# A change to a kernel

A Trainium2 kernel in raw Bass. Each change is traced through the code before it is run; then its result is given, and at the end why.

## The inputs

From the reference program:

~~~python
kernel_name = 'mk_gnn_preln_d1_gnn_r8_fca230'
_drawn_inputs = setup_inputs
def setup_inputs(seed: int=0):
    np.random.seed(seed)
    _w = jnp.asarray
    def _rec_inputs():
        import jax
        import jax.numpy as jnp
        _gk = jax.random.key(seed)
        x = -0.000202 + 1 * jax.random.normal(jax.random.fold_in(_gk, 1), (6250, 64), jnp.float32)
        _s = jax.random.randint(jax.random.fold_in(_gk, 2), (100000,), 0, 6250, jnp.int32)
        _d = jax.random.randint(jax.random.fold_in(_gk, 3), (100000,), 0, 6250, jnp.int32)
        _loop = jnp.arange(6250, dtype=jnp.int32)
        src = jnp.concatenate([_s, _d, _loop])
        dst = jnp.concatenate([_d, _s, _loop])
        _o = jnp.argsort(dst, stable=True)
        src = src[_o]
        dst = dst[_o]
        edge_attr_64 = -5.16925e-05 + 1.00005 * jax.random.normal(jax.random.fold_in(_gk, 11), (206250, 64), jnp.float32)
        return (x, src, dst, edge_attr_64)
    x, src, dst, edge_attr_64 = _rec_inputs()
    def _L0_gnn_setup():
        import jax, jax.numpy as jnp
        import numpy as np
        N_NODES = 12500
        N_EDGES = 200000
        D = 64
        key = jax.random.key(seed)
        ks = jax.random.split(key, 7)
        x = jax.random.normal(ks[0], (N_NODES, D), dtype=jnp.float32)
        edge_index = jax.random.randint(ks[1], (2, N_EDGES), 0, N_NODES, dtype=jnp.int64)
        edge_attr = jax.random.normal(ks[2], (N_EDGES, D), dtype=jnp.float32)
        s = 1.0 / np.sqrt(D)
        W1 = jax.random.normal(ks[3], (D, D), dtype=jnp.float32) * s
        b1 = jnp.zeros((D,), dtype=jnp.float32)
        W2 = jax.random.normal(ks[4], (D, D), dtype=jnp.float32) * s
        b2 = jnp.zeros((D,), dtype=jnp.float32)
        return {'x': x, 'edge_index': edge_index, 'edge_attr': edge_attr, 'W1': W1, 'b1': b1, 'W2': W2, 'b2': b2}
    _L0_gnn_all = _L0_gnn_setup()
    _L0_gnn_in = {k: v for k, v in _L0_gnn_all.items() if k in ('W1', 'b1', 'W2', 'b2')}
    del _L0_gnn_all
    return {'x': x, 'src': src, 'dst': dst, 'edge_attr_64': edge_attr_64, 'L0_gnn_W1': _L0_gnn_in['W1'], 'L0_gnn_b1': _L0_gnn_in['b1'], 'L0_gnn_W2': _L0_gnn_in['W2'], 'L0_gnn_b2': _L0_gnn_in['b2']}
def setup_inputs(seed=0):
    import zlib
    import numpy as np
    out = dict(_drawn_inputs(seed))
    spreads = {'L0_gnn_b1': (0.0, 0.8), 'L0_gnn_b2': (0.0, 0.8)}
    factors = {}
    for name, (base, spread) in spreads.items():
        noise = np.random.default_rng([zlib.crc32(name.encode()), seed]).standard_normal(out[name].shape)
        drawn = base * np.exp(spread * noise) if base else spread * noise
        out[name] = jnp.asarray(drawn.astype(out[name].dtype))
    for name, factor in factors.items():
        out[name] = (out[name] * factor).astype(out[name].dtype)
    return out
~~~

## The kernel

This version passes the check below. Parts that the changes do not touch are left out, as marked.

~~~python
from contextlib import ExitStack
import numpy as np
import concourse.bass as bass
from concourse import mybir
from concourse.alu_op_type import AluOpType as ALU
ACT = mybir.ActivationFunctionType
F32 = mybir.dt.float32
I32 = mybir.dt.int32
AX_X = mybir.AxisListType.X
P = 128
D = 64
EPS = 1e-5
N_NODES = 6250
N_EDGES = 206250
NODES_PER_PART = -(-N_NODES // P)
NODES_PAD = NODES_PER_PART * P
GROUP = 7
N_GROUPS = NODES_PER_PART // GROUP
assert N_GROUPS * GROUP == NODES_PER_PART
TILES_PER_CHUNK = 13
CHUNK = TILES_PER_CHUNK * P
N_CHUNKS = -(-N_EDGES // CHUNK)
EDGES_PAD = N_CHUNKS * CHUNK
SLOTS = 4
TURNS = N_CHUNKS // SLOTS
assert TURNS * SLOTS == N_CHUNKS
WIN = 64
AGG_COLS = NODES_PAD + WIN
N_BLOCKS = NODES_PAD // WIN
BANK = 512
TURN_ROWS = (4, GROUP - 4)
FIRST_HALF = 4
POOL_CENTRES = (1, 3, 5)
# ... lines 34 to 46 stand in the diff
F16 = mybir.dt.float16
BF16 = mybir.dt.bfloat16
# ... lines 49 to 68 stand in the diff
    key_table = nc.dram_tensor("key_table", [P, P * PE_MAX], F16, kind="Internal").ap()
    with ExitStack() as ctx:
        def sb(name, shape, dt=F32):
            return ctx.enter_context(nc.sbuf_tensor(name, shape, dt))
        def sem(name):
            return ctx.enter_context(nc.semaphore(name))
        xh = sb("xh", [P, 2 * NODES_PER_PART, D])
        x_a = xh[:, 0:NODES_PER_PART, :]
# ... lines 77 to 83 stand in the diff
        row_sum = sb("row_sum", [P, NODES_PER_PART])
        row_mean = sb("row_mean", [P, NODES_PER_PART])
# ... lines 86 to 92 left out
        iota_i = sb("iota_i", [P, P], I32)
        iota_p = sb("iota_p", [P, 1], I32)
        iota_f = sb("iota_f", [P, P])
        iota_pf = sb("iota_pf", [P, 1])
        ident = sb("ident", [P, P])
        ones_col = sb("ones_col", [P, 1])
        dst_i = sb("dst_i", [P, N_CHUNKS, TILES_PER_CHUNK], I32)
        dst_f = sb("dst_f", [P, N_CHUNKS, TILES_PER_CHUNK])
        base_i = sb("base_i", [P, N_CHUNKS], I32)
        base_f = sb("base_f", [P, N_CHUNKS])
        rel = sb("rel", [P, N_CHUNKS, TILES_PER_CHUNK])
# ... lines 104 to 106 left out
        outside = sb("outside", [P, 1])
        outside_i = sb("outside_i", [1, 1], I32)
        idx = [sb(f"idx{u}", [P, TILES_PER_CHUNK], I32) for u in range(SLOTS)]
        edge = [sb(f"edge{u}", [P, TILES_PER_CHUNK, D]) for u in range(SLOTS)]
        gath = [sb(f"gath{u}", [P, TILES_PER_CHUNK, D]) for u in range(SLOTS)]
# ... lines 112 to 117 left out
        cand_mask = sb("cand_mask", [P, N_CHUNKS * PE_MAX, CAND])
        key_iota_i = sb("key_iota_i", [P, KEY_BLOCKS], I32)
        key_iota = sb("key_iota", [P, KEY_BLOCKS])
        table_hi = sb("table_hi", [P, KEY_BLOCKS, D, CAND], F16)
        table_lo = sb("table_lo", [P, KEY_BLOCKS, D, CAND], F16)
        key = [sb(f"key{u}", [P, P * PE_MAX], F16) for u in range(SLOTS)]
        keyhot = [sb(f"keyhot{i}", [P, KEY_BLOCKS, P * PE_MAX], F16) for i in range(2)]
        quot_k = [keyhot[0][:, 2 * i:2 * i + 2, :].rearrange("p a e -> p (a e)").bitcast(F32) for i in range(2)]
        scratch = x_sq[:, :, :].rearrange("p j d -> p (j d)")[:, 0:4 * N_CHUNKS * PE_MAX]
        src_cf, quot_c0, quot_c1, cand = [
            scratch[:, i * N_CHUNKS * PE_MAX:(i + 1) * N_CHUNKS * PE_MAX].rearrange("p (c r) -> p c r", r=PE_MAX)
            for i in range(4)]
# ... lines 130 to 153 stand in the diff
        dve_step = sem("dve_step")
        centred = sem("centred")
        squared = sem("squared")
        summed_sq = sem("summed_sq")
        std_ready = sem("std_ready")
        h_ready = sem("h_ready")
        h_stored = sem("h_stored")
        turned = sem("turned")
        turned_copied = sem("turned_copied")
        outside_ready = sem("outside_ready")
        outside_counted = sem("outside_counted")
        flag_ready = sem("flag_ready")
# ... lines 166 to 168 left out
        table_made = sem("table_made")
        key_loaded = [sem(f"key_loaded{u}") for u in range(SLOTS)]
        keyhot_ready = sem("keyhot_ready")
        cands_ready = sem("cands_ready")
        masked = sem("masked")
        selected = sem("selected")
        idx_loaded = [sem(f"idx_loaded{u}") for u in range(SLOTS)]
        edge_loaded = [sem(f"edge_loaded{u}") for u in range(SLOTS)]
        gathered = [sem(f"gathered{u}") for u in range(SLOTS)]
        slot_taken = sem("slot_taken")
        summed = sem("summed")
# ... lines 180 to 185 left out
        accumulated = sem("accumulated")
# ... lines 187 to 200 left out
        layer1_done = sem("layer1_done")
        z1_ready = sem("z1_ready")
        layer2_done = sem("layer2_done")
        out_ready = sem("out_ready")
        out_stored = sem("out_stored")
        again_layer1 = sem("again_layer1")
        again_z1 = sem("again_z1")
        again_layer2 = sem("again_layer2")
        again_out = sem("again_out")
        again_stored = sem("again_stored")
        def gather_rows(u, tiles, signal):
            for r in range(tiles):
                nc.gpsimd.indirect_dma_start(
                    out=gath[u][:, r, :], out_offset=None, in_=h_table,
                    in_offset=bass.IndirectOffsetOnAxis(ap=idx[u][:, r:r + 1], axis=0),
                ).then_inc(signal, 16)
        def first(t):
            return isinstance(t, int) and t == 0
# ... lines 219 to 225 stand in the diff
                for upper in (True, False) if r < last_tile else (False, True):
                    if upper:
                        last = nc.tensor.matmul(bank[:, 0:WIN], msg[u][:, r, :, :].rearrange("p h d -> p (h d)"),
# ... lines 229 to 232 left out
            last.then_inc(signal, 1)
# ... lines 234 to 248 left out
        def first_layer(n, k, bank, done, last_read):
            if last_read is not None:
                nc.tensor.wait_ge(*last_read)
            nc.tensor.matmul(bank[0:D, 0:STEP_COLS], w1_sb[:, :], agg[:, k * STEP_COLS:(k + 1) * STEP_COLS],
# ... lines 253 to 259 stand in the diff
            if last_read is not None:
                nc.tensor.wait_ge(*last_read)
            for i in range(GROUP):
                nodes = z1[:, 2 * (g % 2):2 * (g % 2) + 2, :].rearrange("p k n -> p (k n)")[:, i * P:(i + 1) * P]
                last = nc.tensor.matmul(bank[:, i * D:(i + 1) * D], nodes, w2_sb[:, :],
                                        start=True, stop=True)
            last.then_inc(done, 1)
        def add_residual(n, g, bank, done, ready):
            nc.vector.wait_ge(done, n + 1)
            nc.vector.tensor_tensor(out_sb[:, group_rows(g), :], x_b[:, group_rows(g), :],
                                    bank[:, 0:GROUP * D].rearrange("p (j d) -> p j d", d=D),
                                    ALU.add).then_inc(ready, 1)
        block = ctx.enter_context(nc.Block())
        @block.sync
        def _(sp):
# ... lines 275 to 281 left out
            for u in range(SLOTS):
                sp.dma_start(key[u][:, :], key_table[u].partition_broadcast(P)).then_inc(key_loaded[u], 16)
            for g in range(N_GROUPS):
                sp.wait_ge(h_ready, g + 1)
                sp.dma_start(h_store[:, g, :], h_a[:, group_rows(g), :].rearrange("p b d -> p (b d)")
                             ).then_inc(h_stored, 16)
            for u in range(SLOTS):
                sp.dma_start(edge[u][:, :, :], edges_t[u]).then_inc(edge_loaded[u], 16)
# ... lines 290 to 308 stand in the diff
            sp.wait_ge(flag_ready, 1)
            flag = sp.value_load(outside_i[0:1, 0:1], min_val=0, max_val=P)
            with sp.If(flag > 0):
                with sp.Fori(0, N_CHUNKS) as c:
                    sp.wait_ge(g_free, c + 1)
                    sp.dma_start(idx[0][:, :], src_t[bass.ds(c, 1)].rearrange("c p r -> (c p) r")).then_inc(g_idx_loaded, 16)
                    sp.dma_start(edge[0][:, :, :], edges_t[bass.ds(c, 1)].rearrange("c p r d -> (c p) r d")).then_inc(g_edge_loaded, 16)
                for g in range(EARLY_GROUPS):
                    sp.wait_ge(again_out, g + 1)
                    sp.dma_start(out[:, group_rows(g), :], out_sb[:, group_rows(g), :]).then_inc(again_stored, 16)
                sp.wait_ge(again_stored, 16 * EARLY_GROUPS)
            sp.wait_ge(out_ready, N_GROUPS)
            sp.dma_start(out[:, group_rows(EARLY_GROUPS), :], out_sb[:, group_rows(EARLY_GROUPS), :]
                         ).then_inc(out_stored, 16)
            sp.wait_ge(out_stored, 16 * N_GROUPS)
        @block.gpsimd
        def _(pool):
# ... lines 326 to 344 stand in the diff
                with pool.Fori(0, N_CHUNKS) as c:
                    pool.wait_ge(g_free, c + 1)
                    pool.wait_ge(g_idx_loaded, c * 16 + 16)
                    pool.sem_inc(slot_taken, 1)
                    gather_rows(0, TILES_PER_CHUNK, g_gathered)
        @block.scalar
        def _(act):
# ... lines 352 to 359 left out
            for g in range(N_GROUPS):
                if g in POOL_CENTRES:
                    act.wait_ge(centred_by_pool, POOL_CENTRES.index(g) + 1)
                else:
                    act.wait_ge(centred, g + 1 - sum(k < g for k in POOL_CENTRES))
                nc.scalar.activation(x_sq[:, group_rows(g), :], x_a[:, group_rows(g), :], ACT.Square
                                     ).then_inc(squared, 1)
            for groups in (range(FIRST_HALF), range(FIRST_HALF, N_GROUPS)):
                j = slice(groups[0] * GROUP, (groups[-1] + 1) * GROUP)
# ... lines 369 to 404 stand in the diff
                with act.Fori(0, N_CHUNKS) as c:
                    act.wait_ge(g_summed, c + 1)
                    top_part(0).then_inc(g_top, 1)
                    act.wait_ge(g_rest, c + 1)
# ... lines 409 to 417 stand in the diff
            def then(ins):
                steps[0] += 1
                ins.then_inc(dve_step, 1)
# ... lines 421 to 432 stand in the diff
                                        ALU.mult).then_inc(mean_ready, 1)
# ... lines 434 to 436 left out
            for g in range(N_GROUPS):
                dve.wait_ge(x_loaded[g], 16)
                nc.vector.tensor_reduce(row_sum[:, group_rows(g)], x_a[:, group_rows(g), :], AX_X,
                                        ALU.add).then_inc(dve_sums, 1)
# ... lines 441 to 447 left out
            for half, groups in enumerate((range(FIRST_HALF), range(FIRST_HALF, N_GROUPS))):
# ... lines 449 to 451 left out
                for g in groups:
                    dve.wait_ge(squared, g + 1)
                    nc.vector.scalar_tensor_tensor(
# ... lines 455 to 486 stand in the diff
                then(nc.vector.scalar_tensor_tensor(out=cand[:, :, :], in0=quot_c0[:, :, :], scalar=-float(CAND),
                                                    in1=src_cf[:, :, :], op0=ALU.mult, op1=ALU.add))
            def outside_edges():
                then(nc.vector.tensor_reduce(rel_max[:, :], rel[:, :, :], mybir.AxisListType.XY, ALU.max))
                then(nc.vector.tensor_reduce(rel_min[:, :], rel[:, :, :], mybir.AxisListType.XY, ALU.min))
                then(nc.vector.tensor_reduce(early_base[:, :], base_f[:, EARLY_CHUNK:], AX_X, ALU.min))
                then(nc.vector.tensor_scalar(low[:, :], rel_min[:, :], 0.0, None, ALU.is_lt))
                then(nc.vector.scalar_tensor_tensor(out=outside_0[:, :], in0=rel_max[:, :], scalar=float(WIN),
                                                    in1=low[:, :], op0=ALU.is_ge, op1=ALU.max))
# ... lines 496 to 525 stand in the diff
                                        .to_broadcast([P, TILES_PER_CHUNK, WIN]),
# ... lines 527 to 534 stand in the diff
                                        ALU.add).then_inc(summed, 1)
# ... lines 536 to 543 left out
            def accumulate(t, u):
# ... lines 545 to 547 left out
                if u > 0 or not first(t):
# ... lines 549 to 558 stand in the diff
                    sum_edges(*back(t, u, 1))
                if since >= 2:
# ... lines 561 to 606 stand in the diff
            for u in range(1, SLOTS):
                accumulate(TURNS - 1, u)
            dve.wait_ge(accumulated, N_CHUNKS)
            dve.wait_ge(flag_ready, 1)
            flag = dve.value_load(outside_i[0:1, 0:1], min_val=0, max_val=P)
            with dve.If(flag > 0):
                dve.wait_ge(out_stored, 16 * EARLY_GROUPS)
# ... lines 614 to 624 left out
                with dve.Fori(0, N_CHUNKS) as c:
# ... lines 626 to 636 left out
                    with dve.Fori(0, N_BLOCKS) as b:
# ... lines 638 to 646 left out
                        nc.vector.tensor_tensor(agg[:, bass.ds(b * WIN, WIN)], agg[:, bass.ds(b * WIN, WIN)],
                                                ps[0][:, 0:WIN], ALU.add).then_inc(g_accumulated, 1)
                        dve.wait_ge(g_accumulated, done + 1)
# ... lines 650 to 653 left out
        def _(pe):
# ... lines 655 to 660 stand in the diff
                        for i in range(n):
# ... lines 662 to 681 stand in the diff
                    last.then_inc(cands_ready, 1)
            def scatter_chunk(t, u):
                c = t * SLOTS + u
                pe.wait_ge(onehot_ready, c + 1)
                if u >= 2 or not first(t):
# ... lines 687 to 694 stand in the diff
            candidates(0, 3)
            scatter_chunk(0, 0)
            with pe.Fori(1, EARLY_TURNS[0]) as t:
# ... lines 698 to 723 stand in the diff
            pe.wait_ge(accumulated, N_CHUNKS)
            with pe.If(flag > 0):
                with pe.Fori(0, N_CHUNKS) as c:
                    pe.wait_ge(g_msg, c + 1)
                    pe.sem_inc(g_begun, 1)
                    with pe.Fori(0, N_BLOCKS) as b:
# ... lines 730 to 751 stand in the diff
    x = np.asarray(x)
# ... lines 753 to 762 left out
    arrays = {
# ... lines 764 to 770 left out
        "edges_t": edges.reshape(N_CHUNKS, TILES_PER_CHUNK, P, D).transpose(0, 2, 1, 3),
# ... lines 772 to 778 stand in the diff
    args = [nc.dram_tensor(name, a.shape, mybir.dt.from_np(a.dtype), kind="ExternalInput").ap()
# ... lines 780 to 784 left out
~~~

## The check

Each version is built for the chip and then run in the instruction-level simulator with its race detector on. The run must end, and the outputs must be finite and agree with the reference within bounds. A version can fail by a data race, a semaphore race, a deadlock, NaN or inf, wrong values, a read of memory that it has not written, or a refusal by the build. The simulator fills memory that was never written with NaN and refuses most reads of bytes that still belong to an earlier tile.

## Change 1, to the kernel above

~~~diff
--- before.py
+++ after.py
@@ -34,13 +34,15 @@
 STEP_COLS = GROUP * P // 2
 EARLY_GROUPS = N_GROUPS - 1
 EARLY_NODES = EARLY_GROUPS * GROUP * P
-EARLY_CHUNK = -(-EARLY_NODES * N_EDGES // (N_NODES * CHUNK)) + 3
+EARLY_CHUNK = -(-EARLY_NODES * N_EDGES // (N_NODES * CHUNK)) + 4
 EARLY_TURNS = range(28, TURNS)
 assert SLOTS * EARLY_TURNS[0] <= EARLY_CHUNK + 2
 PE_TILES = (3, 4, 3, 4)
+PE_FIRST = (2, 2, 3, 4)
+PE_LAST = ((3, 3, 3, 3), (3, 2, 3, 2), (3, 2, 3, 3))
 PE_MAX = max(PE_TILES)
 PE_TURN = sum(PE_TILES)
-PE_BEFORE = [sum(PE_TILES[:u]) for u in range(SLOTS + 1)]
+assert PE_FIRST[-1] == PE_TILES[-1] and PE_MAX == max(*PE_FIRST, *PE_LAST[0], *PE_LAST[1], *PE_LAST[2])
 CAND = GROUP
 KEY_BLOCKS = N_GROUPS
 CAND_BANKS = 4
@@ -49,20 +51,44 @@
 SCALE = 2048.0
 assert D ** 0.5 * SCALE < 65504
 ROUND = 1.5 * 2.0 ** 23
-def pool_tiles(u):
-    return TILES_PER_CHUNK - PE_TILES[u]
-def last_use(pos):
-    same = [q for q in range(pos) if q % CAND_BANKS == pos % CAND_BANKS]
+def pe_tiles(t, u):
+    if isinstance(t, int):
+        return PE_FIRST[u] if t == 0 else PE_LAST[t - EARLY_TURNS[0]][u] if t in EARLY_TURNS else PE_TILES[u]
+    return PE_TILES[u]
+def pool_tiles(t, u):
+    return TILES_PER_CHUNK - pe_tiles(t, u)
+def pe_before(t, u, i=0):
+    if isinstance(t, int):
+        return sum(pe_tiles(c // SLOTS, c % SLOTS) for c in range(t * SLOTS + u)) + i
+    return t * PE_TURN + (sum(PE_FIRST) - PE_TURN + sum(PE_TILES[:u]) + i)
+def pool_through(t, u):
+    if isinstance(t, int):
+        return sum(pool_tiles(k, u) for k in range(t + 1))
+    return t * pool_tiles(1, u) + pool_tiles(0, u)
+def cand_bank(t, u, i):
+    if isinstance(t, int) and t == 0:
+        return (sum(PE_FIRST[:u]) + i + PE_TURN - sum(PE_FIRST)) % CAND_BANKS
+    if isinstance(t, int) and t in EARLY_TURNS:
+        return (pe_before(t, u, i) - pe_before(EARLY_TURNS[0], 0)) % CAND_BANKS
+    return (sum(PE_TILES[:u]) + i) % CAND_BANKS
+def bank_uses_before(t, u, i):
+    if isinstance(t, int):
+        used = [pe_before(k // SLOTS, k % SLOTS, j) + 1 for k in range(t * SLOTS + u + 1)
+                for j in range(pe_tiles(k // SLOTS, k % SLOTS))
+                if (k < t * SLOTS + u or j < i) and cand_bank(k // SLOTS, k % SLOTS, j) == cand_bank(t, u, i)]
+        return used[-1] if used else None
+    place = sum(PE_TILES[:u]) + i
+    same = [q for q in range(place) if q % CAND_BANKS == place % CAND_BANKS]
     if same:
-        return 0, same[-1]
-    return 1, [q for q in range(PE_TURN) if q % CAND_BANKS == pos % CAND_BANKS][-1]
-EARLY_WORK = [work for g in range(EARLY_GROUPS) for work in (("first", 2 * g), ("first", 2 * g + 1), ("second", g))]
-LATE_WORK = [("first", 2 * EARLY_GROUPS), ("first", 2 * EARLY_GROUPS + 1), ("second", EARLY_GROUPS)]
+        return pe_before(t, 0, same[-1] + 1)
+    return pe_before(t, 0, [q for q in range(PE_TURN) if q % CAND_BANKS == place % CAND_BANKS][-1] + 1 - PE_TURN)
 EARLY_AT = EARLY_CHUNK + 4
-EARLY_PER_CHUNK = -(-len(EARLY_WORK) // (N_CHUNKS - EARLY_AT))
-def early_work(c):
-    at = (c - EARLY_AT) * EARLY_PER_CHUNK
-    return EARLY_WORK[at:at + EARLY_PER_CHUNK] if at >= 0 else []
+assert EARLY_AT + EARLY_GROUPS < N_CHUNKS
+def early_first(c):
+    return c - EARLY_AT if 0 <= c - EARLY_AT < EARLY_GROUPS else None
+LATE_STEPS = (2 * EARLY_GROUPS, 2 * EARLY_GROUPS + 1)
+def early_second(c):
+    return early_first(c - 1)
 def build(nc, x_rows, x_cols, src_t, src_keys, src_cands, dst_t, base_t, edges_t, w1, b1, w2, b2, out):
     h_table = nc.dram_tensor("h_table", [NODES_PAD, D], F32, kind="Internal").ap()
     h_store = h_table.rearrange("(a p b) d -> p a (b d)", a=N_GROUPS, p=P)
@@ -77,7 +103,7 @@
         h_a = xh[:, NODES_PER_PART:, :]
         edge_sum, rest = [x_a.rearrange("p j d -> p (j d)")[:, i * TILES_PER_CHUNK * D:(i + 1) * TILES_PER_CHUNK * D]
                           .rearrange("p (r d) -> p r d", d=D) for i in range(2)]
-        z1 = h_a[0:D].rearrange("p j d -> p (j d)")[:, 0:4 * STEP_COLS].rearrange("p (k n) -> p k n", k=4)
+        z1 = h_a[0:D + 1].rearrange("p j d -> p (j d)")[:, 0:4 * STEP_COLS].rearrange("p (k n) -> p k n", k=4)
         x_sq = sb("x_sq", [P, NODES_PER_PART, D])
         out_sb = x_sq
         x_b = sb("x_b", [P, NODES_PER_PART, D])
@@ -130,24 +156,26 @@
         picked = [sb(f"picked{i}", [P, D, CAND]) for i in range(PE_MAX)]
         agg = sb("agg", [2 * D, AGG_COLS])
         w1_sb = sb("w1_sb", [2 * D, D])
-        w2_sb = sb("w2_sb", [D, D])
+        w2_sb = sb("w2_sb", [D + 1, D])
         b1_sb = sb("b1_sb", [D, 1])
-        b2_sb = sb("b2_sb", [P, D])
         stray, stray_lo = [
             done.rearrange("p a b -> p (a b)")[:, 0:N_CHUNKS * TILES_PER_CHUNK]
             .rearrange("p (c r) -> p c r", r=TILES_PER_CHUNK) for done in (out_sb[:, :, :], cand_mask[:, :, :])]
         stray_rel = sb("stray_rel", [P, TILES_PER_CHUNK])
         ps = [ctx.enter_context(nc.psum_tensor(f"ps{i}", [P, BANK], F32)) for i in range(4)]
-        ps_iota = iota_f[:, 0:WIN]
         ps_cand = [ctx.enter_context(nc.psum_tensor(f"ps_cand{i}", [P, BANK], F32)) for i in range(CAND_BANKS)]
         x_loaded = [sem(f"x_loaded{g}") for g in range(N_GROUPS)]
         meta_loaded = sem("meta_loaded")
         keys_loaded = sem("keys_loaded")
         dve_sums = sem("dve_sums")
-        residual_ready = sem("residual_ready")
+        agg_zeroed = sem("agg_zeroed")
+        places_made = sem("places_made")
+        masks_made = sem("masks_made")
+        ones_made = sem("ones_made")
         weights_loaded = sem("weights_loaded")
         consts_made = sem("consts_made")
         iota_made = sem("iota_made")
+        place_step = sem("place_step")
         ident_made = sem("ident_made")
         mean_ready = sem("mean_ready")
         centred_by_pool = sem("centred_by_pool")
@@ -219,7 +247,7 @@
         def back(t, u, n):
             return (t, u - n) if u >= n else (t - 1, u - n + SLOTS)
         def iota_grid():
-            return ps_iota.unsqueeze(1).to_broadcast([P, TILES_PER_CHUNK, WIN])
+            return iota_f[:, 0:WIN].unsqueeze(1).to_broadcast([P, TILES_PER_CHUNK, WIN])
         def scatter(u, o, bank, signal):
             last_tile = TILES_PER_CHUNK - 1
             for r in range(TILES_PER_CHUNK):
@@ -253,7 +281,7 @@
                              start=True, stop=True).then_inc(done, 1)
         def first_relu(n, k, bank, done, ready):
             nc.scalar.wait_ge(done, n + 1)
-            nc.scalar.activation(z1[:, k % 4, :], bank[0:D, 0:STEP_COLS], ACT.Relu,
+            nc.scalar.activation(z1[0:D, k % 4, :], bank[0:D, 0:STEP_COLS], ACT.Relu,
                                  bias=b1_sb[:, 0:1]).then_inc(ready, 1)
         def second_layer(n, g, bank, ready, done, last_read):
             nc.tensor.wait_ge(ready, 2 * n + 2)
@@ -290,19 +318,26 @@
             sp.dma_start(b1_sb[:, :], b1).then_inc(weights_loaded, 16)
             for half in range(2):
                 sp.dma_start(w1_sb[half * D:(half + 1) * D, :], w1).then_inc(weights_loaded, 16)
-            sp.dma_start(w2_sb[:, :], w2).then_inc(weights_loaded, 16)
-            sp.dma_start(b2_sb[:, :], b2.partition_broadcast(P)).then_inc(weights_loaded, 16)
+            sp.dma_start(w2_sb[0:D, :], w2).then_inc(weights_loaded, 16)
+            sp.dma_start(w2_sb[D:D + 1, :], b2).then_inc(weights_loaded, 16)
             sp.dma_start(x_b[:, :, :], x_cols).then_inc(weights_loaded, 16)
-            with sp.Fori(1, TURNS) as t:
-                for u in range(SLOTS):
-                    sp.wait_ge(keyhot_ready, t * SLOTS + (u + 1 - SLOTS))
-                    sp.dma_start(key[u][:, :],
-                                 key_table[bass.ds(t * SLOTS + u, 1)].rearrange("c e -> (c e)").partition_broadcast(P)
-                                 ).then_inc(key_loaded[u], 16)
-                    sp.wait_ge(gathered[u], t * (16 * pool_tiles(u)))
-                    sp.dma_start(idx[u][:, :], src_t[bass.ds(t * SLOTS + u, 1)].rearrange("c p r -> (c p) r")).then_inc(idx_loaded[u], 16)
-                    sp.wait_ge(summed, t * SLOTS + (u + 1 - SLOTS))
-                    sp.dma_start(edge[u][:, :, :], edges_t[bass.ds(t * SLOTS + u, 1)].rearrange("c p r d -> (c p) r d")).then_inc(edge_loaded[u], 16)
+            def load_chunk(t, u):
+                row = bass.ds(t * SLOTS + u, 1)
+                sp.wait_ge(keyhot_ready, t * SLOTS + (u + 1 - SLOTS))
+                sp.dma_start(key[u][:, :], key_table[row].rearrange("c e -> (c e)").partition_broadcast(P)
+                             ).then_inc(key_loaded[u], 16)
+                sp.wait_ge(gathered[u], 16 * pool_through(t - 1, u) if isinstance(t, int) else
+                           t * (16 * pool_tiles(1, u)) + 16 * (pool_tiles(0, u) - pool_tiles(1, u)))
+                sp.dma_start(idx[u][:, :], src_t[row].rearrange("c p r -> (c p) r")).then_inc(idx_loaded[u], 16)
+                sp.wait_ge(summed, t * SLOTS + (u + 1 - SLOTS))
+                sp.dma_start(edge[u][:, :, :], edges_t[row].rearrange("c p r d -> (c p) r d")
+                             ).then_inc(edge_loaded[u], 16)
+            with sp.Fori(1, EARLY_TURNS[0]) as t:
+                for u in range(SLOTS):
+                    load_chunk(t, u)
+            for t in EARLY_TURNS:
+                for u in range(SLOTS):
+                    load_chunk(t, u)
             for g in range(EARLY_GROUPS):
                 sp.wait_ge(out_ready, g + 1)
                 sp.dma_start(out[:, group_rows(g), :], out_sb[:, group_rows(g), :]).then_inc(out_stored, 16)
@@ -326,19 +361,36 @@
             nc.gpsimd.iota(iota_i[:, :], [[1, P]], base=0, channel_multiplier=0).then_inc(iota_made, 1)
             nc.gpsimd.iota(iota_p[:, :], [[0, 1]], base=0, channel_multiplier=1).then_inc(iota_made, 1)
             nc.gpsimd.iota(key_iota_i[:, :], [[P, KEY_BLOCKS]], base=0, channel_multiplier=1).then_inc(iota_made, 1)
+            pool.wait_ge(iota_made, 3)
+            nc.gpsimd.memset(agg[D:, :], 0.0).then_inc(agg_zeroed, 1)
+            pool.wait_ge(agg_zeroed, 1)
+            nc.gpsimd.memset(agg[0:D, NODES_PAD:], 0.0).then_inc(agg_zeroed, 1)
+            pool.wait_ge(agg_zeroed, 2)
             for g in POOL_CENTRES:
                 pool.wait_ge(mean_ready, g + 1)
                 centre(nc.gpsimd, g).then_inc(centred_by_pool, 1)
+            pool.wait_ge(meta_loaded, 16 * 3)
+            nc.gpsimd.tensor_copy(base_f[:, :], base_i[:, :]).then_inc(place_step, 1)
+            nc.gpsimd.tensor_copy(dst_f[:, :, :], dst_i[:, :, :]).then_inc(place_step, 1)
+            pool.wait_ge(place_step, 2)
+            nc.gpsimd.tensor_tensor(rel[:, :, :], dst_f[:, :, :],
+                                    base_f[:, :].unsqueeze(2).to_broadcast([P, N_CHUNKS, TILES_PER_CHUNK]),
+                                    ALU.subtract).then_inc(places_made, 1)
             pool.wait_ge(h_stored, 16 * N_GROUPS)
             for u in range(SLOTS):
                 pool.wait_ge(idx_loaded[u], 16)
-                gather_rows(u, pool_tiles(u), gathered[u])
-            with pool.Fori(1, TURNS) as t:
-                for u in range(SLOTS):
-                    pool.wait_ge(idx_loaded[u], t * 16 + 16)
-                    pool.wait_ge(summed, t * SLOTS + (u + 1 - SLOTS))
-                    pool.sem_inc(slot_taken, 1)
-                    gather_rows(u, pool_tiles(u), gathered[u])
+                gather_rows(u, pool_tiles(0, u), gathered[u])
+            def gather_chunk(t, u):
+                pool.wait_ge(idx_loaded[u], t * 16 + 16)
+                pool.wait_ge(summed, t * SLOTS + (u + 1 - SLOTS))
+                pool.sem_inc(slot_taken, 1)
+                gather_rows(u, pool_tiles(t, u), gathered[u])
+            with pool.Fori(1, EARLY_TURNS[0]) as t:
+                for u in range(SLOTS):
+                    gather_chunk(t, u)
+            for t in EARLY_TURNS:
+                for u in range(SLOTS):
+                    gather_chunk(t, u)
             pool.wait_ge(flag_ready, 1)
             flag = pool.value_load(outside_i[0:1, 0:1], min_val=0, max_val=P)
             with pool.If(flag > 0):
@@ -369,36 +421,37 @@
                 act.wait_ge(summed_sq, groups[-1] + 1)
                 nc.scalar.activation(row_std[:, j], row_ssq[:, j], ACT.Sqrt, bias=eps_col[:, 0:1],
                                      scale=1.0 / D).then_inc(std_ready, 1)
+            agg_rows = agg[0:D, 0:NODES_PAD].rearrange("d (a p b) -> d a b p", a=N_GROUPS, b=GROUP)
             for g in range(N_GROUPS):
                 act.wait_ge(h_ready, g + 1)
                 nc.scalar.activation(table_hi[:, g, :, :], h_a[:, group_rows(g), :].rearrange("p b d -> p d b"),
                                      ACT.Copy, scale=SCALE).then_inc(table_hi_made, 1)
-            agg_rows = agg[0:D, 0:NODES_PAD].rearrange("d (a p b) -> d a b p", a=N_GROUPS, b=GROUP)
-            for g in range(N_GROUPS):
                 for bank, n in enumerate(TURN_ROWS):
                     b = sum(TURN_ROWS[:bank])
                     act.wait_ge(turned, g * len(TURN_ROWS) + bank + 1)
                     nc.scalar.activation(agg_rows[:, g, b:b + n, :],
                                          ps[bank][0:D, 0:n * P].rearrange("d (b p) -> d b p", p=P),
                                          ACT.Copy).then_inc(turned_copied, 1)
-            def round_chunk(t, u):
+            def round_chunk(t, u, between=None):
                 act.wait_ge(summed, t * SLOTS + (u + 1))
                 top_part(u).then_inc(top_ready, 1)
+                if between is not None:
+                    for k in (2 * between, 2 * between + 1):
+                        first_relu(k, k, ps[2 + k % 2], layer1_done, z1_ready)
                 act.wait_ge(rest_ready, t * SLOTS + (u + 1))
                 middle_part(u).then_inc(middle_ready, 1)
             with act.Fori(0, EARLY_TURNS[0]) as t:
                 for u in range(SLOTS):
                     round_chunk(t, u)
-            n = 0
+            act.wait_ge(table_made, N_GROUPS)
+            act.wait_ge(masks_made, 1)
+            nc.scalar.activation(z1[D:D + 1, :, :].rearrange("p k n -> p (k n)"),
+                                 cand_mask[D:D + 1, :, :].rearrange("p t b -> p (t b)")[:, 0:4 * STEP_COLS],
+                                 ACT.Copy, scale=0.0, bias=1.0).then_inc(ones_made, 1)
+            act.wait_ge(weights_loaded, 16 * 6)
             for t in EARLY_TURNS:
                 for u in range(SLOTS):
-                    for layer, k in early_work(t * SLOTS + u):
-                        if layer == "first":
-                            if n == 0:
-                                act.wait_ge(weights_loaded, 16 * 6)
-                            first_relu(n, k, ps[2], layer1_done, z1_ready)
-                            n += 1
-                    round_chunk(t, u)
+                    round_chunk(t, u, early_first(t * SLOTS + u + 1))
             act.wait_ge(flag_ready, 1)
             flag = act.value_load(outside_i[0:1, 0:1], min_val=0, max_val=P)
             with act.If(flag > 0):
@@ -409,9 +462,8 @@
                     middle_part(0).then_inc(g_middle, 1)
                 for k in range(2 * EARLY_GROUPS):
                     first_relu(k, k, ps[k % 2], again_layer1, again_z1)
-            for layer, k in LATE_WORK:
-                if layer == "first":
-                    first_relu(k, k, ps[k % 2], layer1_done, z1_ready)
+            for k in LATE_STEPS:
+                first_relu(k, k, ps[k % 2], layer1_done, z1_ready)
         @block.vector
         def _(dve):
             steps = [0]
@@ -421,12 +473,27 @@
                 dve.wait_ge(dve_step, steps[0])
             nc.vector.memset(ones_col[:, :], 1.0)
             nc.vector.memset(eps_col[:, :], EPS).then_inc(consts_made, 1)
+            dve.wait_ge(iota_made, 3)
+            nc.vector.tensor_copy(key_iota[:, :], key_iota_i[:, :])
+            nc.vector.tensor_copy(iota_pf[:, :], iota_p[:, :])
+            then(nc.vector.tensor_copy(iota_f[:, :], iota_i[:, :]))
+            nc.vector.tensor_scalar(ident[:, :], iota_f[:, :], iota_pf[:, 0:1], None,
+                                    ALU.is_equal).then_inc(ident_made, 1)
             def quotient(out, steps_of, n):
                 then(nc.vector.tensor_scalar(steps_of[0], n, 1.0 / CAND, -(CAND // 2) / CAND, ALU.mult, ALU.add))
                 then(nc.vector.tensor_scalar(steps_of[1], steps_of[0], ROUND, None, ALU.add))
                 return nc.vector.tensor_scalar(out, steps_of[1], -ROUND, None, ALU.add)
             dve.wait_ge(keys_loaded, 16)
             quotient(key_h[:, :], quot_k, src_k[:, :]).then_inc(keys_made, 1)
+            def compare_keys(t, u):
+                n = pe_tiles(t, u) * P
+                dve.wait_ge(key_loaded[u], t * 16 + 16)
+                if u >= 2 or not first(t):
+                    dve.wait_ge(cands_ready, pe_before(*back(t, u, 1)))
+                for a in range(KEY_BLOCKS):
+                    last = nc.vector.tensor_scalar(keyhot[u % 2][:, a, 0:n], key[u][:, P * PE_MAX - n:],
+                                                   key_iota[:, a:a + 1], 1.0 / SCALE, ALU.is_equal, ALU.mult)
+                last.then_inc(keyhot_ready, 1)
             def means(g):
                 dve.wait_ge(dve_sums, g + 1)
                 nc.vector.tensor_scalar(row_mean[:, group_rows(g)], row_sum[:, group_rows(g)], 1.0 / D, None,
@@ -455,32 +522,21 @@
                         out=h_a[:, group_rows(g), :], in0=x_a[:, group_rows(g), :], scalar=0.0,
                         in1=row_rstd[:, group_rows(g)].unsqueeze(2).to_broadcast([P, GROUP, D]),
                         op0=ALU.max, op1=ALU.mult).then_inc(h_ready, 1)
-            dve.wait_ge(iota_made, 3)
-            nc.vector.tensor_copy(key_iota[:, :], key_iota_i[:, :])
-            nc.vector.tensor_copy(iota_pf[:, :], iota_p[:, :])
-            then(nc.vector.tensor_copy(iota_f[:, :], iota_i[:, :]))
-            nc.vector.tensor_scalar(ident[:, :], iota_f[:, :], iota_pf[:, 0:1], None,
-                                    ALU.is_equal).then_inc(ident_made, 1)
+            compare_keys(0, 0)
             for g in range(N_GROUPS):
                 dve.wait_ge(table_hi_made, g + 1)
                 nc.vector.scalar_tensor_tensor(out=table_lo[:, g, :, :],
                                                in0=h_a[:, group_rows(g), :].rearrange("p b d -> p d b"), scalar=SCALE,
                                                in1=table_hi[:, g, :, :], op0=ALU.mult, op1=ALU.subtract
                                                ).then_inc(table_made, 1)
-            def scatter_places():
-                then(nc.vector.tensor_copy(dst_f[:, :, :], dst_i[:, :, :]))
-                then(nc.vector.tensor_copy(base_f[:, :], base_i[:, :]))
-                then(nc.vector.tensor_tensor(rel[:, :, :], dst_f[:, :, :],
-                                             base_f[:, :].unsqueeze(2).to_broadcast([P, N_CHUNKS, TILES_PER_CHUNK]),
-                                             ALU.subtract))
             def candidate_masks(chunks):
                 tiles = slice(chunks.start * PE_MAX, chunks.stop * PE_MAX)
                 n = tiles.stop - tiles.start
-                then(nc.vector.tensor_tensor(cand_mask[:, tiles, :],
-                                             cand[:, chunks, :].rearrange("p c r -> p (c r)").unsqueeze(2)
-                                             .to_broadcast([P, n, CAND]),
-                                             iota_f[:, 0:CAND].unsqueeze(1).to_broadcast([P, n, CAND]),
-                                             ALU.is_equal))
+                return nc.vector.tensor_tensor(cand_mask[:, tiles, :],
+                                               cand[:, chunks, :].rearrange("p c r -> p (c r)").unsqueeze(2)
+                                               .to_broadcast([P, n, CAND]),
+                                               iota_f[:, 0:CAND].unsqueeze(1).to_broadcast([P, n, CAND]),
+                                               ALU.is_equal)
             def candidate_numbers():
                 then(nc.vector.tensor_copy(src_cf[:, :, :], src_c[:, :, :]))
                 then(quotient(quot_c0[:, :, :], (quot_c0[:, :, :], quot_c1[:, :, :]), src_cf[:, :, :]))
@@ -496,30 +552,20 @@
                 nc.vector.scalar_tensor_tensor(out=outside[:, :], in0=early_base[:, :], scalar=float(EARLY_NODES),
                                                in1=outside_0[:, :], op0=ALU.is_lt, op1=ALU.max
                                                ).then_inc(outside_ready, 1)
-            def compare_keys(t, u):
-                n = PE_TILES[u] * P
-                dve.wait_ge(key_loaded[u], t * 16 + 16)
-                if u >= 2 or not first(t):
-                    before, last = (0, PE_BEFORE[u - 1]) if u >= 2 else (1, PE_BEFORE[u + SLOTS - 1])
-                    dve.wait_ge(cands_ready, (t - before) * PE_TURN + last)
-                for a in range(KEY_BLOCKS):
-                    last = nc.vector.tensor_scalar(keyhot[u % 2][:, a, 0:n], key[u][:, P * PE_MAX - n:],
-                                                   key_iota[:, a:a + 1], 1.0 / SCALE, ALU.is_equal, ALU.mult)
-                last.then_inc(keyhot_ready, 1)
-            def combine(t, u):
+            def combine(t, u, between=None):
                 c = t * SLOTS + u
-                for i in range(PE_TILES[u]):
-                    n = t * PE_TURN + (PE_BEFORE[u] + i)
-                    buf = (PE_BEFORE[u] + i) % CAND_BANKS
-                    mask = cand_mask[:, bass.ds(c * PE_MAX + (PE_MAX - PE_TILES[u] + i), 1), :]
-                    dve.wait_ge(cands_ready, n + 1)
+                for i in range(pe_tiles(t, u)):
+                    buf = cand_bank(t, u, i)
+                    mask = cand_mask[:, bass.ds(c * PE_MAX + (PE_MAX - pe_tiles(t, u) + i), 1), :]
+                    dve.wait_ge(cands_ready, pe_before(t, u, i) + 1)
                     nc.vector.tensor_tensor(picked[i][:, :, :],
                                             ps_cand[buf][:, 0:D * CAND].rearrange("p (d b) -> p d b", b=CAND),
                                             mask.to_broadcast([P, D, CAND]), ALU.mult).then_inc(masked, 1)
-                for i in range(PE_TILES[u]):
-                    n = t * PE_TURN + (PE_BEFORE[u] + i)
-                    dve.wait_ge(masked, n + 1)
-                    nc.vector.tensor_reduce(gath[u][:, pool_tiles(u) + i, :], picked[i][:, :, :], AX_X,
+                if between is not None:
+                    add_residual(between, between, ps[3], layer2_done, out_ready)
+                for i in range(pe_tiles(t, u)):
+                    dve.wait_ge(masked, pe_before(t, u, i) + 1)
+                    nc.vector.tensor_reduce(gath[u][:, pool_tiles(t, u) + i, :], picked[i][:, :, :], AX_X,
                                             ALU.add).then_inc(selected, 1)
                 nc.vector.tensor_tensor(onehot[u][:, :, :], iota_grid(),
                                         rel[:, bass.ds(c, 1), :].rearrange("p c r -> p (c r)").unsqueeze(2)
@@ -527,8 +573,9 @@
                                         ALU.is_equal).then_inc(onehot_ready, 1)
             def sum_edges(t, u):
                 dve.wait_ge(edge_loaded[u], t * 16 + 16)
-                dve.wait_ge(gathered[u], t * (16 * pool_tiles(u)) + 16 * pool_tiles(u))
-                dve.wait_ge(selected, t * PE_TURN + PE_BEFORE[u + 1])
+                dve.wait_ge(gathered[u], 16 * pool_through(t, u) if isinstance(t, int) else
+                            t * (16 * pool_tiles(1, u)) + 16 * pool_tiles(0, u))
+                dve.wait_ge(selected, pe_before(t, u, pe_tiles(t, u)))
                 if u > 0 or not first(t):
                     dve.wait_ge(rest_ready, t * SLOTS + u)
                 nc.vector.tensor_tensor(edge_sum, gath[u][:, :, :], edge[u][:, :, :],
@@ -549,10 +596,11 @@
                     dve.wait_ge(accumulated, c)
                 nc.vector.tensor_tensor(agg[:, bass.ds(base, WIN)], agg[:, bass.ds(base, WIN)],
                                         ps[u % 2][:, 0:WIN], ALU.add).then_inc(accumulated, 1)
-            def chunk(t, u, since=4):
-                compare_keys(t, u)
+            def chunk(t, u, since=4, between=None):
+                if since > 0:
+                    compare_keys(t, u)
                 if since >= 1:
-                    combine(*back(t, u, 1))
+                    combine(*back(t, u, 1), between)
                 if since >= 2:
                     take_rest(*back(t, u, 2))
                 if since >= 1:
@@ -561,46 +609,32 @@
                     take_lowest(*back(t, u, 2))
                 if since >= 4:
                     accumulate(*back(t, u, 4))
-            chunk(0, 0, since=0)
             dve.wait_ge(meta_loaded, 16 * 3)
             candidate_numbers()
-            candidate_masks(slice(0, SLOTS))
-            scatter_places()
+            then(candidate_masks(slice(0, SLOTS)))
+            dve.wait_ge(places_made, 1)
             chunk(0, 1, since=1)
-            candidate_masks(slice(SLOTS, N_CHUNKS))
+            candidate_masks(slice(SLOTS, N_CHUNKS)).then_inc(masks_made, 1)
             chunk(0, 2, since=2)
-            outside_edges()
             chunk(0, 3, since=3)
-            nc.vector.memset(agg[D:, :], 0.0)
-            nc.vector.memset(agg[0:D, NODES_PAD:AGG_COLS], 0.0)
+            dve.wait_ge(turned_copied, N_GROUPS * len(TURN_ROWS))
+            dve.wait_ge(agg_zeroed, 2)
+            with dve.Fori(1, EARLY_TURNS[0]) as t:
+                for u in range(SLOTS):
+                    chunk(t, u)
             dve.wait_ge(weights_loaded, 16 * 6)
-            nc.vector.tensor_tensor(x_b[:, :, :], x_b[:, :, :],
-                                    b2_sb[:, :].unsqueeze(1).to_broadcast([P, NODES_PER_PART, D]),
-                                    ALU.add).then_inc(residual_ready, 1)
-            dve.wait_ge(turned_copied, N_GROUPS * len(TURN_ROWS))
-            dve.wait_ge(residual_ready, 1)
-            with dve.Fori(1, EARLY_TURNS[0]) as t:
-                for u in range(SLOTS):
-                    chunk(t, u)
-            n = 0
             for t in EARLY_TURNS:
                 for u in range(SLOTS):
+                    chunk(t, u, between=early_second(t * SLOTS + u - 1))
+                    if (t, u) == (EARLY_TURNS[0], 0):
+                        outside_edges()
                     if (t, u) == (EARLY_TURNS[0], 1):
                         dve.wait_ge(outside_counted, 1)
                         nc.vector.tensor_copy(outside_i[0:1, 0:1], ps[2][0:1, 0:1]).then_inc(flag_ready, 1)
-                    chunk(t, u)
-                    for layer, g in early_work(t * SLOTS + u - 1):
-                        if layer == "second":
-                            add_residual(n, g, ps[3], layer2_done, out_ready)
-                            n += 1
             combine(TURNS - 1, SLOTS - 1)
             take_rest(TURNS - 1, SLOTS - 2)
             sum_edges(TURNS - 1, SLOTS - 1)
             take_lowest(TURNS - 1, SLOTS - 2)
-            for layer, g in early_work(N_CHUNKS - 1):
-                if layer == "second":
-                    add_residual(n, g, ps[3], layer2_done, out_ready)
-                    n += 1
             accumulate(TURNS - 1, 0)
             take_rest(TURNS - 1, SLOTS - 1)
             take_lowest(TURNS - 1, SLOTS - 1)
@@ -655,6 +689,7 @@
             def turn_h():
                 pe.wait_ge(ident_made, 1)
                 for g in range(N_GROUPS):
+                    pe.wait_ge(h_ready, g + 1)
                     for bank, n in enumerate(TURN_ROWS):
                         if g >= 1:
                             pe.wait_ge(turned_copied, (g - 1) * len(TURN_ROWS) + bank + 1)
@@ -662,20 +697,21 @@
                             last = nc.tensor.transpose(ps[bank][0:D, i * P:(i + 1) * P],
                                                        h_a[:, g * GROUP + sum(TURN_ROWS[:bank]) + i, :], ident[:, :])
                         last.then_inc(turned, 1)
-            def candidates(t, u):
+            def candidates(t, u, between=None):
                 c = t * SLOTS + u
                 pe.wait_ge(keyhot_ready, c + 1)
-                for i in range(PE_TILES[u]):
-                    pos = PE_BEFORE[u] + i
-                    turns, place = last_use(pos)
-                    if turns == 0 or not first(t):
-                        pe.wait_ge(masked, (t - turns) * PE_TURN + (place + 1))
+                for i in range(pe_tiles(t, u)):
+                    if i == 1 and between is not None:
+                        second_layer(between, between, ps[3], z1_ready, layer2_done, None)
+                    bank = ps_cand[cand_bank(t, u, i)]
+                    uses = bank_uses_before(t, u, i)
+                    if uses is not None:
+                        pe.wait_ge(masked, uses)
                     for a in range(KEY_BLOCKS):
                         if first(t) and u == 0 and i == 0:
                             pe.wait_ge(table_made, a + 1)
                         for half in (table_hi, table_lo):
-                            last = nc.tensor.matmul(ps_cand[pos % CAND_BANKS][:, 0:D * CAND],
-                                                    keyhot[u % 2][:, a, i * P:(i + 1) * P],
+                            last = nc.tensor.matmul(bank[:, 0:D * CAND], keyhot[u % 2][:, a, i * P:(i + 1) * P],
                                                     half[:, a, :, :].rearrange("p d b -> p (d b)"),
                                                     start=(a == 0 and half is table_hi),
                                                     stop=(a == KEY_BLOCKS - 1 and half is table_lo))
@@ -687,8 +723,8 @@
                     pe.wait_ge(accumulated, c - 1)
                 pe.wait_ge(msg_ready, c + 1)
                 scatter(u, u, ps[u % 2], scattered)
+            turn_h()
             candidates(0, 0)
-            turn_h()
             candidates(0, 1)
             candidates(0, 2)
             pe.wait_ge(turned_copied, N_GROUPS * len(TURN_ROWS))
@@ -698,26 +734,24 @@
                 for u in range(SLOTS):
                     candidates(t, u)
                     scatter_chunk(*back(t, u, 3))
-            pe.wait_ge(outside_ready, 1)
-            nc.tensor.matmul(ps[2][0:1, 0:1], outside[:, :], ones_col[:, :], start=True,
-                             stop=True).then_inc(outside_counted, 1)
-            done = {"first": 0, "second": 0}
             for t in EARLY_TURNS:
                 for u in range(SLOTS):
                     c = t * SLOTS + u
-                    candidates(t, u)
+                    candidates(t, u, early_second(c))
                     scatter_chunk(*back(t, u, 3))
-                    for layer, k in early_work(c):
-                        n = done[layer]
-                        if n == 0 and layer == "first":
-                            pe.wait_ge(accumulated, EARLY_CHUNK)
-                            pe.wait_ge(flag_ready, 1)
-                            pe.wait_ge(weights_loaded, 16 * 6)
-                        if layer == "first":
-                            first_layer(n, k, ps[2], layer1_done, (z1_ready, n) if n else None)
-                        else:
-                            second_layer(n, k, ps[3], z1_ready, layer2_done, (out_ready, n) if n else None)
-                        done[layer] += 1
+                    if (t, u) == (EARLY_TURNS[0], 0):
+                        pe.wait_ge(outside_ready, 1)
+                        nc.tensor.matmul(ps[2][0:1, 0:1], outside[:, :], ones_col[:, :], start=True,
+                                         stop=True).then_inc(outside_counted, 1)
+                    g = early_first(c)
+                    if g == 0:
+                        pe.wait_ge(accumulated, EARLY_CHUNK)
+                        pe.wait_ge(flag_ready, 1)
+                        pe.wait_ge(weights_loaded, 16 * 6)
+                        pe.wait_ge(ones_made, 1)
+                    if g is not None:
+                        for k in (2 * g, 2 * g + 1):
+                            first_layer(k, k, ps[2 + k % 2], layer1_done, (out_ready, g) if k % 2 and g else None)
             for u in range(1, SLOTS):
                 scatter_chunk(TURNS - 1, u)
             flag = pe.value_load(outside_i[0:1, 0:1], min_val=0, max_val=P)
@@ -730,22 +764,16 @@
                         pe.wait_ge(g_onehot, c * N_BLOCKS + b + 1)
                         scatter(0, 0, ps[0], g_scattered)
                 pe.wait_ge(g_accumulated, N_CHUNKS * N_BLOCKS)
-                done = {"first": 0, "second": 0}
-                for layer, k in EARLY_WORK:
-                    n = done[layer]
-                    if layer == "first":
-                        first_layer(n, k, ps[k % 2], again_layer1, (again_z1, n - 1) if n >= 2 else None)
-                    else:
-                        second_layer(n, k, ps[2 + k % 2], again_z1, again_layer2, (again_out, n - 1) if n >= 2 else None)
-                    done[layer] += 1
+                for g in range(EARLY_GROUPS):
+                    for k in (2 * g, 2 * g + 1):
+                        first_layer(k, k, ps[k % 2], again_layer1, (again_z1, k - 1) if k >= 2 else None)
+                    second_layer(g, g, ps[2 + g % 2], again_z1, again_layer2, (again_out, g - 1) if g >= 2 else None)
                 pe.wait_ge(again_z1, 2 * EARLY_GROUPS)
                 pe.wait_ge(again_out, EARLY_GROUPS)
             pe.wait_ge(out_ready, EARLY_GROUPS)
-            for layer, k in LATE_WORK:
-                if layer == "first":
-                    first_layer(k, k, ps[k % 2], layer1_done, None)
-                else:
-                    second_layer(k, k, ps[2], z1_ready, layer2_done, None)
+            for k in LATE_STEPS:
+                first_layer(k, k, ps[k % 2], layer1_done, None)
+            second_layer(EARLY_GROUPS, EARLY_GROUPS, ps[2], z1_ready, layer2_done, None)
 def kernel(x, src, dst, edge_attr_64, L0_gnn_W1, L0_gnn_b1, L0_gnn_W2, L0_gnn_b2):
     from concourse import bacc
     from concourse.bass_utils import run_bass_kernel_spmd
@@ -772,7 +800,7 @@
         "w1": np.asarray(L0_gnn_W1),
         "b1": np.asarray(L0_gnn_b1).reshape(D, 1),
         "w2": np.asarray(L0_gnn_W2),
-        "b2": np.asarray(L0_gnn_b2),
+        "b2": np.asarray(L0_gnn_b2).reshape(1, D),
     }
     arrays = {name: np.ascontiguousarray(a) for name, a in arrays.items()}
     nc = bacc.Bacc("TRN2", target_bir_lowering=False, num_devices=1)
~~~

### Trace

1. Inventory, in diff order.
 - Constants: `EARLY_CHUNK` +4; new `PE_FIRST` and `PE_LAST`; helpers `pe_tiles`, `pe_before`, `pool_through`, `cand_bank`, `bank_uses_before`, `early_first`, `early_second`.
 - Buffers: `z1` has 65 rows, `w2_sb` 65 rows, `b2_sb` is gone; semaphores `agg_zeroed`, `places_made`, `masks_made`, `ones_made`, `place_step` are new and `residual_ready` is gone.
 - SP: b2 goes into `w2_sb` row 64; `load_chunk` runs in Fori(1,28) and then unrolled.
 - Pool: zeroes agg, computes `base_f`, `dst_f`, `rel`; gathers a varying tile count.
 - ACT: table and turn loops merged; ones row written; relus inside `round_chunk`.
 - DVE: iota work and `compare_keys(0,0)` are earlier; residual sits inside `combine`; `outside_edges` is later.
 - PE: `turn_h` first; `second_layer` inside `candidates`; first layers use ps[2] and ps[3].
 - Fallback loops and the b2 shape change.

2. Constants. 5376*206250/(6250*1664) rounds up to 107, so EARLY_CHUNK is 111. The assert asks 112 <= 113. EARLY_AT is 115 and 115+6 < 124. Sums: PE_FIRST 11, PE_TILES 14, PE_LAST 12, 10, 11; PE_MAX is 4 and PE_FIRST[-1] equals PE_TILES[-1]. All asserts hold.

3. Does symbolic `pe_before` agree with the real counts? t=1 gives 14-3 = 11. For (t-1,3) at t=1 it gives 0-3+10 = 7, and the real count is 2+2+3 = 7. At t=28 the integer sum is 11+27*14 = 389, and 28*14-3 = 389. They agree.

4. Bank rotation. Turn 0 positions 0..10 take banks 3,0,1,2,3,0,1,2,3,0,1. A symbolic turn takes place%4 over 14 places. For t=1 `bank_uses_before` gives place 0: 14-3-1 = 10 (position 9, bank 0); place 1: 11 (position 10, bank 1); place 2: 8 (position 7, bank 2); place 3: 9 (position 8, bank 3). Each matches. `combine(t-1,3)` at t=1 reads banks (10+i)%4, and turn 0 wrote (7+i+3)%4, the same. Turn 28 restarts at bank 0 and its integer list searches back through turn 27. No chunk has over four consecutive banks, so no wait points inside its own chunk.

5. Gather counts. The symbolic SP wait for u=0 at t=1 is 160+16 = 176 = 16*11. `sum_edges` waits t*160+176, which is turns 0 through t. A tile changing hands: turn 27 slot 1 has DVE write tile 9, and turn 28 has Pool write it; `gather_chunk` waits `summed` at t*4+u-3 first. In the other direction, tile 10 of slot 3 goes from Pool in turn 29 to DVE in turn 30; DVE had waited on `gathered[3]` for turn 29. Key columns, mask index `PE_MAX - pe_tiles + i` and output tile `pool_tiles + i` all name the last tiles, so values match.

6. Is the keyhot ring safe? `compare_keys` for chunk c waits for candidates through c-2; at (0,2) that is 2, which is chunk 0. The early `compare_keys(0,0)` needs `key_iota`, now written above it, and `key_loaded[0]`, a DMA that SP issues before its `h_ready` waits. It overwrites the `quot_k` alias, whose last reader is many DVE instructions earlier and fed the keys that came back through that DMA. The store between is in omitted lines.

7. Start. `turn_h` waits `ident_made` and `h_ready`; ACT makes table_hi[g] and then waits `turned`; neither needs `candidates(0,0)`. `table_lo` waits only for ACT. From g=1 a bank waits `turned_copied` for its earlier use. No cycle.

8. Pool work. The agg memsets cover rows 64.. and columns 6272.. of rows 0..63; ACT writes rows 0..63, columns below 6272: disjoint. DVE waits `agg_zeroed` 2 and `turned_copied` before the first accumulate in turn 1. The Trainium skill warns that consecutive Pool instructions are no barrier between cores; `pool.wait_ge(place_step, 2)` stands before `rel`, and DVE waits `places_made`. All operands are in SBUF.

9. Ones row. ACT writes partition 64, 4*448 = 1792 columns of h_a, reading 1792 of cand_mask's 124*4*7 = 3472. The mask is finite, and ACT's affine gives 0*mask+1 = 1. `masks_made` follows both mask writes (the first by `then`). Earlier h_a readers: table_lo by `table_made` 7, table_hi by the same wait, since DVE waits `table_hi_made` before each table_lo, transposes by `turned`, the h_store DMA through h_stored, gathers, `gathered`, `summed`. PE waits `ones_made` before any `second_layer`. K=65 is within 128, both operands start at partition 0, and row 64 of `w2_sb` is in the six `weights_loaded` DMAs. Relus write rows 0:64 only, so ones persist. The residual loses b2 and the product gains it; the fallback and the last group take the same path.

10. Early schedule. First layers are at PE c=115+g, relus in ACT round 114+g, second layers in PE candidates 116+g before tile 1 (every count is at least 2), residuals in DVE chunk 117+g.
 Could the `out_ready` g wait in PE c=115+g close a loop? It needs DVE chunk 116+g: candidates 115+g, already issued before it on PE, and second layer g-1, inside those candidates. That needs relus g-1 in ACT round 113+g, which need first layer g-1 at PE c=114+g, whose own wait is `out_ready` g-1 from DVE chunk 115+g. In that chunk the residual comes before `take_rest(113+g)` and `take_lowest(113+g)`, so ACT's middle part is reached. For g=0 there is no `out_ready` wait; accumulated 111 comes from DVE chunk 114 and the flag from chunk 113. Dependencies descend, so there is no loop.

11. Banks ps[2] and ps[3]. first(2g+1) writes ps[3]; relu reads it; second_layer waits z1_ready 2g+2; the residual reads; first(2g+3) waits out_ready g+1. ps[2] is rewritten by first(2g+2) with no own wait, but PE passed z1_ready 2g+2 in the candidates just before. The flag copy from ps[2] ends before `flag_ready`. For z1 slots, relu 2g+4 follows first layer g+2, issued after second layer g; the skill states matmuls complete in program order.

12. Flag. PE waits `outside_ready` at c=112. DVE sends it after chunk 112, whose `accumulate(108)` needs only PE's scatter at c=111. DVE takes `outside_counted` after chunk 113, whose scatter 109 precedes the count matmul at c=112. Chunk 111 starts near node 184704/33 = 5597, above 5376, so the flag should stay 0 and later accumulates miss the columns the early layers read.

13. Late part. Accumulated 124 and out_ready 6 precede layers 12 and 13 in ps[0], ps[1]; the second layer waits z1_ready 14. Its residual is in omitted lines.

14. Weighing. No step leaves a fault. The riskiest access is ACT's ones row over h_a, closed by `act.wait_ge(table_made, N_GROUPS)` with `turned` and `summed`; next is the unguarded ps[2] rewrite, closed by the z1_ready wait in `second_layer`. A little doubt remains over the immediate bias on Copy. The forecast is a pass.

Verdict before the run: it passes the check (chance of passing: 84 in 100).

### Result

The version passed the check.

## Why change 1 passed

A near version failed with a data race:

~~~text
RaceCondition: Single-core race (core 0)
WRITE(xh) without proper synchronization with prior op READ(xh) which is PE instruction #1, but this WRITE is only synchronized with PE instructions through #0.
Prior Instruction I-2758 :  PE Matmult wait:S[ident_made]>=1 out=[dt.float32@ps0_set:[[512, 64], [1, 128]]] in=[dt.float32@ident_set:[[128, 128], [1, 128]], dt.float32@xh_set+3136:[[6272, 128], [1, 64]]] start_tensor_calc=True stop_tensor_calc=True is_transpose=True tile_size=(128, 64) tile_position=(0, 0) 
[cut]
~~~

From that version to this one:

~~~diff
--- before.py
+++ after.py
@@ -690,4 +690,5 @@
                 pe.wait_ge(ident_made, 1)
                 for g in range(N_GROUPS):
+                    pe.wait_ge(h_ready, g + 1)
                     for bank, n in enumerate(TURN_ROWS):
                         if g >= 1:
~~~

The weak place is `turn_h()`. It now runs first on PE, ahead of `candidates(0, 0)`. In the earlier kernel `candidates(0, 0)` came first and took `pe.wait_ge(table_made, a + 1)` for all seven blocks. Each `table_made` increment follows the writing of `h_a` for that group, so the transposes needed no wait of their own. There `ident_made` also came after the `h_ready` writes on DVE.

The change moves both: `ident` is built before the means and `h_a`, and the `table_made` waits come after the transposes. Without `pe.wait_ge(h_ready, g + 1)`, the first transpose needs only `ident_made`. It could read `h_a` before DVE writes it.

The near version's message shows this. I-2758 is a PE transpose with `wait:S[ident_made]>=1`, reading `xh_set+3136`. Since 49 × 64 = 3136, that is the first column of `h_a`. The message does not name the unordered WRITE(xh); it is likely DVE's `scalar_tensor_tensor` into `h_a` that increments `h_ready`. The only differing line is the `h_ready` wait, and with it the run passes.

The deciding rule comes from the code and agrees with the Trainium skill: engines run their own streams and are ordered only by semaphores. Stale transposes on a chip are likely without the wait; not run.

The trace in hindsight. The forecast was right. Step 7 quotes the deciding wait, "`turn_h` waits `ident_made` and `h_ready`", but uses it only to rule out a cycle. It does not say that the moved `ident_made` and the reordered `candidates(0, 0)` had removed the older protection, so that this wait alone orders the read. Step 14 names the ones row as the riskiest access instead. The recounts hold: 111, 389, 176, 3472, 5597 and the bank uses 10, 11, 8, 9. Step 6 rests on a left-out store of the keys and step 13 on a left-out residual. The pass settles for the simulator the doubt over the immediate bias on Copy, and shows no cycle in the early schedule; neither is settled for the chip.

To carry over. When a change moves an engine's first reads of a buffer ahead of a block that held the waits, or moves a semaphore's increment earlier, find for each moved read the wait that now orders it after the write.
